# A change to a kernel

A Trainium2 kernel in raw Bass. Each change is traced through the code before it is run; then its result is given, and at the end why.

## The inputs

From the reference program:

~~~python
kernel_name = 'mk_cond_seq_d1_seqx_r2_8b4419'
_drawn_inputs = setup_inputs
def setup_inputs(seed: int=0):
    np.random.seed(seed)
    _w = jnp.asarray
    def _rec_inputs():
        import jax
        import jax.numpy as jnp
        _rk = jax.random.key(seed)
        x = -0.0003929 + 0.9999 * jax.random.normal(jax.random.fold_in(_rk, 1), (4, 1024, 512), jnp.float32)
        _lenS = 1024 - jax.random.randint(jax.random.fold_in(_rk, 7), (4,), 0, max(1, 1024 // 4) + 1, jnp.int32)
        _lenS2 = 1024 - jax.random.randint(jax.random.fold_in(_rk, 8), (4,), 0, max(1, 1024 // 4) + 1, jnp.int32)
        cond_256 = -0.0209273 + 1.04763 * jax.random.normal(jax.random.fold_in(_rk, 11), (4, 128), jnp.float32)
        return (x, cond_256)
    x, cond_256 = _rec_inputs()
    def _L0_cond_setup():
        import jax, jax.numpy as jnp
        import numpy as np
        EPS = 1e-06
        def act_quant(x):
            scale = 127.0 / jnp.clip(jnp.max(jnp.abs(x), axis=-1, keepdims=True), 1e-05, None)
            return jnp.clip(jnp.round(x * scale), -128.0, 127.0) / scale
        def weight_quant(w):
            scale = 1.0 / jnp.clip(jnp.mean(jnp.abs(w)), 1e-05, None)
            return jnp.clip(jnp.round(w * scale), -1.0, 1.0) / scale
        key = jax.random.key(seed)
        k0, k1, k2, k3, k4 = jax.random.split(key, 5)
        B, S, D, FF, C = (4, 2048, 512, 2048, 128)
        return {'x': jax.random.normal(k0, (B, S, D), jnp.float32), 'cond': jax.random.normal(k1, (B, C), jnp.float32), 'norm_w': jax.random.normal(k2, (D, C), jnp.float32) * 0.02, 'up_w': jax.random.normal(k3, (2 * FF, D), jnp.float32) * 0.02, 'down_w': jax.random.normal(k4, (D, FF), jnp.float32) * 0.02}
    _L0_cond_all = _L0_cond_setup()
    _L0_cond_in = {k: v for k, v in _L0_cond_all.items() if k in ('norm_w', 'up_w', 'down_w')}
    del _L0_cond_all
    return {'x': x, 'cond_256': cond_256, 'L0_cond_norm_w': _L0_cond_in['norm_w'], 'L0_cond_up_w': _L0_cond_in['up_w'], 'L0_cond_down_w': _L0_cond_in['down_w']}
def setup_inputs(seed=0):
    import zlib
    import numpy as np
    out = dict(_drawn_inputs(seed))
    spreads = {}
    factors = {}
    for name, (base, spread) in spreads.items():
        noise = np.random.default_rng([zlib.crc32(name.encode()), seed]).standard_normal(out[name].shape)
        drawn = base * np.exp(spread * noise) if base else spread * noise
        out[name] = jnp.asarray(drawn.astype(out[name].dtype))
    for name, factor in factors.items():
        out[name] = (out[name] * factor).astype(out[name].dtype)
    return out
~~~

## The kernel

This version passes the check below. Parts that the changes do not touch are left out, as marked.

~~~python
import math
from contextlib import ExitStack
import concourse.bass as bass
from concourse import mybir
P = 128
ALU = mybir.AluOpType
ACT = mybir.ActivationFunctionType
F32 = mybir.dt.float32
I32 = mybir.dt.int32
FP16 = mybir.dt.float16
BF16 = mybir.dt.bfloat16
AX = mybir.AxisListType
# ... lines 13 to 20 left out
OA21 = -1
OA22, OA11, OA12, OS3, OS1, OS2, OS4 = range(7)
XB11, XT1, XT2, XT3, XB21, XB22, XN4, XB12 = range(8)
NOP = 7
# ... lines 25 to 33 left out
):
    T, D = x_rows.shape
    NB, _, cols = x_cols.shape
    C, B = cond_t.shape
    J = up_t.shape[0]
    KT = D // P
    TB = T // NB
    HB = TB // 2
    TT = TB // P
    WJ = 2 * KT * P
    WO = NOP * 2 * P
    WA = 4 * 2 * P
    WS = 4 * 2 * P
    WL = WA + WS
    PAD = 2 * P
    XO = NOP * 2 * HB
    PER_B = NB // B
    DC = WJ // D
# ... lines 52 to 75 stand in the diff
    def made_at(c, k):
        return made_before(c) + made(c).index(k) + 1
    Q_ORDER = [*range(2, J), 0, 1]
# ... lines 79 to 84 stand in the diff
        def sb(name, shape, dt):
            return ctx.enter_context(nc.sbuf_tensor(name, shape, dt))
        def sem(name):
            return ctx.enter_context(nc.semaphore(name))
        lo_dram = nc.dram_tensor("w_lo_dram", [J, P, WL], FP16, kind="Internal").ap()
        w_hi = sb("w_hi", [P, PAD + J * WO], FP16)
        w_lo = sb("w_lo", [P, LS * WL], FP16)
        w_unscale = sb("w_unscale", [P, J], F32)
        dw = sb("dw", [P, J * D], BF16)
        sums = sb("sums", [P, 2 * WS], F32)
        xt = sb("xt", [P, KT, TB], F32)
        xs = sb("xs", [P, 2, D], F32)
        res = sb("res", [P, 2, D], F32)
        ta = sb("ta", [P, 2, HB], F32)
        tb = sb("tb", [P, 2, HB], F32)
# ... lines 100 to 102 left out
        p5 = sb("p5", [P, 2, HB], F32)
        h = sb("h", [P, (J + 2) * TB], F32)
# ... lines 105 to 114 stand in the diff
                    *[xt[:, k, :] for k in range(KT)]]
        cond_sb = p5[:, 0, 0:B]
# ... lines 117 to 124 left out
        sumsq = sb("sumsq", [P, TT], F32)
        ms = sb("ms", [P, TT], F32)
        rs = sb("rs", [P, TT], F32)
        rs_t = sb("rs_t", [P, TT], F32)
        row_max = sb("row_max", [P, TT], F32)
        row_rec = sb("row_rec", [P, TT], F32)
        row_scale = sb("row_scale", [P, TT], F32)
        dequant = sb("dequant", [P, 2, TT], F32)
        d_sums = sb("d_sums", [P, ND], F32)
        d_sum = sb("d_sum", [P, 1], F32)
        d_one = sb("d_one", [P, 1], F32)
        d_total = sb("d_total", [P, 1], F32)
        d_mean = sb("d_mean", [P, 1], F32)
        d_scale = sb("d_scale", [P, 1], F32)
        ident = sb("ident", [P, P], F32)
        ps_v = ctx.enter_context(nc.psum_tensor("ps_v", [P, NV, TB], F32))
        ps_g = ctx.enter_context(nc.psum_tensor("ps_g", [P, NG, TB], F32))
        ps_y = ctx.enter_context(nc.psum_tensor("ps_y", [P, 2, TB], F32))
# ... lines 143 to 145 left out
        up_loaded = [sem(f"up_loaded{k}") for k in range(RS)]
        sum_loaded = [sem("sum_loaded0"), sem("sum_loaded1")]
        down_sum_loaded = [sem(f"down_sum_loaded{k}") for k in range(4)]
# ... lines 149 to 161 stand in the diff
        cs_scaled = sem("cs_scaled")
        cs_peak = sem("cs_peak")
# ... lines 164 to 170 left out
        s_step = sem("s_step")
        w_hi_ready = sem("w_hi_ready")
# ... lines 173 to 179 stand in the diff
        d_step = sem("d_step")
        d_scale_ready = sem("d_scale_ready")
        d_pass = sem("d_pass")
        dw_ready = sem("dw_ready")
        sumsq_first = sem("sumsq_first")
        sumsq_ready = sem("sumsq_ready")
# ... lines 186 to 189 left out
        t_ready = sem("t_ready")
        x_hi_ready = sem("x_hi_ready")
        x_lo_ready = sem("x_lo_ready")
# ... lines 193 to 198 left out
        val_ready = sem("val_ready")
# ... lines 200 to 212 left out
        q_act_ready = sem("q_act_ready")
        y_ready = sem("y_ready")
# ... lines 215 to 227 stand in the diff
            return {
                XB11: xt[:, 0:2, 0:HB],
                XB12: xt[:, 0:2, HB:TB],
                XT1: ta[:],
                XT2: tb[:],
                XT3: xt[:, 0:2, HB:TB],
                XB21: xt[:, 2:4, 0:HB],
                XB22: xt[:, 2:4, HB:TB],
# ... lines 236 to 254 stand in the diff
            def load_up(j):
                if j >= RS:
                    sp.wait_ge(w_ready, j - RS + 1)
                sp.dma_start(raw[j % RS], up_t[j]).then_inc(up_loaded[j % RS], 16)
            def store_lo(j):
                sp.wait_ge(w_ready, j + 1)
                sp.dma_start(lo_dram[j][:, 0:WA], w_lo[:, (j % LS) * WL:(j % LS) * WL + WA]).then_inc(lo_stored[j % LS], 16)
# ... lines 262 to 268 stand in the diff
                stored, _ = sum_store(k)
                sp.wait_ge(ws_ready, k + 1)
                sp.dma_start(lo_dram[k][:, WA:WL], sum_tile(k)).then_inc(stored, 16)
            def load_lo(n):
                j = n % J
                sp.wait_ge(val_ready, n - LS + 1)
# ... lines 275 to 282 stand in the diff
                        sp.wait_ge(stored, count)
                    sp.dma_start(w_lo[:, at + PAD:at + WL], lo_dram[j][:, PAD:WL]).then_inc(lo_loaded[n % LS], 16)
                else:
# ... lines 286 to 299 stand in the diff
                c, i = divmod(NB * TT - 6 + k, TT)
                sp.dma_start(res_late[k], x_rows[c][:, i * D:(i + 1) * D]).then_inc(late_loaded[k], 16)
            def store_late(k):
                u = NB * TT - 6 + k
                c, i = divmod(u, TT)
                sp.wait_ge(y_done, u + 1)
                sp.dma_start(out[c][:, i * D:(i + 1) * D], res_late[k]).then_inc(late_stored, 16)
            def load_res(c, i):
                u = y_tile(c, i)
                if u >= 2:
                    sp.wait_ge(y_stored[u % 2], 16 * (u // 2))
                else:
                    sp.wait_ge(dw_ready, J)
                sp.dma_start(res[:, u % 2, :], x_rows[c][:, i * D:(i + 1) * D]).then_inc(res_loaded[u % 2], 16)
            def store_y(c, i):
                u = y_tile(c, i)
                sp.wait_ge(y_done, u + 1)
                sp.dma_start(out[c][:, i * D:(i + 1) * D], res[:, u % 2, :]).then_inc(y_stored[u % 2], 16)
            def load_down_sum(k):
                if k >= 4:
# ... lines 320 to 327 stand in the diff
            sp.dma_start(cond_sb, cond_t).then_inc(consts_loaded, 16)
            sp.dma_start(norm_sb, norm_t).then_inc(consts_loaded, 16)
            sp.dma_start(xs_first, x_rows[0]).then_inc(xs_first_loaded, 16)
            load_up(0)
# ... lines 332 to 339 stand in the diff
                    if j + RS < J:
                        load_up(j + RS)
# ... lines 342 to 367 stand in the diff
                    store_y(b - 2, j)
                if b == NB - 1 and j in (4, 5, 6):
                    if j == 4:
                        sp.wait_ge(x_lo_ready, made_before(NB))
# ... lines 372 to 379 left out
            for half in range(2):
                sp.wait_ge(y_done, NB * TT + half)
                sp.dma_start(out[NB - 1][:, (TT - 1) * D + half * D // 2:(TT - 1) * D + (half + 1) * D // 2],
                             res_late[5][:, half * D // 2:(half + 1) * D // 2]).then_inc(late_stored, 16)
            for k in range(2):
                sp.wait_ge(y_stored[k], (NB * TT - 6) // 2 * 16)
            sp.wait_ge(late_stored, 7 * 16)
        @block.tensor
        def _(pe):
            met = set()
            def product(n, op, xop, bank, half, start=False):
                b, j = divmod(n, J)
                if (b, xop) not in met:
                    met.add((b, xop))
                    pe.wait_ge(x_hi_ready, made_at(b, xop))
                    pe.wait_ge(x_lo_ready, made_at(b, xop))
# ... lines 396 to 403 stand in the diff
                    pe.matmul(to, w_hi[:, wh:wh + P], hi, start=start and kt == 0, stop=False, skip_group_check=True)
                    pe.matmul(to, w_hi[:, wh:wh + P], lo, start=False, stop=False, skip_group_check=True)
                    last = pe.matmul(to, w_lo[:, wl:wl + P], hi, start=False, stop=(kt == 1), skip_group_check=True)
                return last
            def direct_first(n):
                b, j = divmod(n, J)
                if b == 0:
# ... lines 411 to 417 stand in the diff
                product(n, OA21, XB12, ps_v[:, n % NV, :], 1)
                if n >= NG:
                    pe.wait_ge(g_ready, n - NG + 1)
                product(n, OA11, XB11, ps_g[:, n % NG, :], 0, start=True)
                product(n, OA11, XB12, ps_g[:, n % NG, :], 1)
            def direct_second(n):
                product(n, OA12, XB21, ps_g[:, n % NG, :], 0)
                product(n, OA12, XB22, ps_g[:, n % NG, :], 1).then_inc(gate_ready, 1)
                product(n, OA22, XB21, ps_v[:, n % NV, :], 0)
                product(n, OA22, XB22, ps_v[:, n % NV, :], 1).then_inc(val_ready, 1)
            def first_pair(n):
                pe.wait_ge(lo_loaded[n % LS], 16 * ((n - J) // LS + 1))
                if n < 3 * J:
                    pe.wait_ge(ws_ready, n % J + 1)
# ... lines 432 to 435 left out
                product(n, OS1, XT1, bank, 1).then_inc(pair_ready, 1)
            def second(n):
                pe.wait_ge(pair_copied, 2 * (sevens(n) + 1))
                product(n, OS2, XT2, ps_v[:, n % NV, :], 0).then_inc(u2_ready, 1)
            def third(n):
                pe.wait_ge(g_seeded, sevens(n) + 1)
                product(n, OS3, XT3, ps_v[:, n % NV, :], 0).then_inc(u3_ready, 1)
            def gates(n):
                bank = ps_g[:, n % NG, :]
                product(n, OA12, XB21, bank, 0)
                product(n, OS4, XB22, bank, 1).then_inc(gate_ready, 1)
            def fourth(n):
                pe.wait_ge(v2_ready, sevens(n) + 1)
                product(n, OA22, XN4, ps_v[:, n % NV, :], 0).then_inc(val_ready, 1)
            def turn(k, column):
                return pe.transpose(ps_y[:, 1, k * P:(k + 1) * P], column.to_broadcast([P, P]), ident[:])
            def turn_peak(j):
# ... lines 453 to 455 left out
                turn(j % 2, peak[:, j % 2:j % 2 + 1]).then_inc(w_rows, 1)
# ... lines 457 to 495 left out
            turn(2, peak[:, 2:3]).then_inc(cs_rows, 1)
# ... lines 497 to 500 left out
            for n in range(NJ + 1):
# ... lines 502 to 505 left out
                elif n < NJ:
# ... lines 507 to 515 left out
                    direct_second(n)
                if b == 0 and j + 2 < J:
# ... lines 518 to 526 stand in the diff
                    if n == spread_rs_at(c):
                        spread_rs(c)
# ... lines 529 to 539 left out
            banks = [ps_v[:, 0, :], ps_v[:, 1, :], ps_v[:, 2, :], ps_g[:, 0, 0:D // 2], ps_g[:, 1, 0:D // 2]]
            def last_down(j, i):
                first, end = (0, D) if i < TT - 1 else (0, D // 2) if i == TT - 1 else (D // 2, D)
# ... lines 543 to 561 left out
        def _(act):
            def copies(n):
                act.wait_ge(pair_ready, sevens(n) + 1)
                act.wait_ge(g_ready, n - NG + 1)
                act.copy(ps_g[:, n % NG, 0:HB], ps_v[:, n % NV, 0:HB]).then_inc(pair_copied, 1)
                if sevens(n) >= 2:
                    act.wait_ge(v2_ready, sevens(n) - 1)
                act.copy(p5[:, sevens(n) % 2, :], ps_v[:, n % NV, HB:TB]).then_inc(pair_copied, 1)
            def gelu(n):
                act.wait_ge(gate_ready, n + 1)
                if n < J:
                    act.wait_ge(w_unscaled, n + 1)
                if n >= 3:
                    act.wait_ge(h_max_ready, n - 2)
                act.activation(g[:, n % 3, :], ps_g[:, n % NG, :], ACT.Gelu,
                               scale=w_unscale[:, n % J:n % J + 1]).then_inc(g_ready, 1)
            def absolute(n):
                b, j = divmod(n, J)
                at = h_home(b, j) * TB
                act.wait_ge(h_ready, n + 1)
                act.activation(g[:, n % 3, :], h[:, at:at + TB], ACT.Abs).then_inc(h_abs_ready, 1)
# ... lines 583 to 595 stand in the diff
                    act.wait_ge(xn_ready, c * KT + 2)
# ... lines 597 to 633 stand in the diff
                act.activation(dw[:, k * D:(k + 1) * D], down_raw[k % 6], ACT.Copy, bias=-ROUND).then_inc(dw_ready, 1)
            square(0, 0)
            square(0, 1)
            weight_bound(0)
            weight_bound(1)
            weight_high(0)
            high(0, XB11)
            high(0, XB12)
            high(0, XB21)
            high(0, XB22)
            for n in range(NJ + 2):
# ... lines 645 to 676 stand in the diff
                if 1 <= b < NB - 1:
                    if j == 2:
                        high(b + 1, XB11)
                        high(b + 1, XT1)
                        high(b + 1, XT2)
                        high(b + 1, XT3)
# ... lines 683 to 700 stand in the diff
                act.activation(h[:, at:at + TB], h[:, at:at + TB], ACT.Copy, bias=ROUND).then_inc(round_step, 1)
                act.wait_ge(round_step, (j + 1) // 2)
# ... lines 703 to 705 left out
        def _(pool):
            pool.memset(ident[:], 0.0).then_inc(ident_ready, 1)
            pool.wait_ge(ident_ready, 1)
            pool.affine_select(out=ident[:], in_=ident[:], compare_op=ALU.not_equal, fill=1.0, base=0,
                               pattern=[[-1, P]], channel_multiplier=1).then_inc(ident_ready, 1)
            def sum_weights(k):
                a21, a22, a11, a12 = [sums[:, (k % 2) * WS + i * 2 * P:(k % 2) * WS + (i + 1) * 2 * P] for i in range(4)]
                pool.wait_ge(sum_loaded[k % 2], (k // 2 + 1) * 16)
                pool.tensor_tensor(a22, a21, a22, ALU.add).then_inc(s_step, 1)
                pool.wait_ge(s_step, 4 * k + 1)
                pool.tensor_tensor(a21, a11, a21, ALU.subtract).then_inc(s_step, 1)
                pool.wait_ge(s_step, 4 * k + 2)
                pool.tensor_tensor(a11, a22, a11, ALU.subtract).then_inc(s_step, 1)
                pool.wait_ge(s_step, 4 * k + 3)
                pool.tensor_tensor(a12, a12, a11, ALU.subtract).then_inc(s_step, 1)
# ... lines 721 to 730 left out
            def quantize_down(k):
                part = down_raw[k % 6]
                pool.wait_ge(down_loaded[k % 6], (k // 6 + 1) * 16)
                pool.tensor_scalar(part, part, d_scale[:], ROUND, ALU.mult, ALU.add).then_inc(d_pass, 1)
                pool.wait_ge(d_pass, 2 * k + 1)
                pool.tensor_scalar(part, part, ROUND + 1.0, ROUND - 1.0, ALU.min, ALU.max).then_inc(d_pass, 1)
# ... lines 737 to 754 stand in the diff
                a, p = peak_all[:, slot:slot + 1], p2[:, slot:slot + 1]
                dve.wait_ge(step, count)
                dve.tensor_scalar(p.bitcast(I32), a.bitcast(I32), EXPONENT, None, ALU.bitwise_and).then_inc(step, 1)
                dve.wait_ge(step, count + 1)
                return dve.tensor_scalar(scale.bitcast(I32), p.bitcast(I32), -1.0,
                                         float((254 << 23) + int(math.log2(top)) * (1 << 23)), ALU.mult, ALU.add)
            def weight_scale(j):
                slot = j % 2
                dve.wait_ge(w_rows, j + 1)
                dve.tensor_reduce(peak_all[:, slot:slot + 1], ps_y[:, 1, slot * P:(slot + 1) * P], AX.X,
# ... lines 765 to 768 left out
            def weight_low(j):
                dve.wait_ge(w_scaled, j + 1)
                dve.wait_ge(w_hi_ready, j + 1)
                if j >= LS:
                    dve.wait_ge(val_ready, j - LS + 1)
                    dve.wait_ge(lo_stored[j % LS], 16 * (j // LS))
                dve.scalar_tensor_tensor(out=w_lo[:, (j % LS) * WL:(j % LS) * WL + WA], in0=raw[j % RS],
                                         scalar=w_scale[:, j:j + 1], in1=w_hi[:, wb(j) - PAD:wb(j) - PAD + WA],
# ... lines 777 to 788 stand in the diff
                                         scalar=w_scale[:, k:k + 1], in1=w_hi[:, wb(k) + WA - PAD:wb(k) + WO],
                                         op0=ALU.mult, op1=ALU.subtract).then_inc(ws_ready, 1)
            def rsqrt(c):
                base = c * RS_STEPS
                if c == 0:
                    dve.wait_ge(sumsq_first, TT)
                else:
                    dve.wait_ge(sumsq_ready, c * TT)
                if c >= 1:
                    dve.wait_ge(rs_rows, c)
                dve.tensor_scalar(ms[:], sumsq[:], 1.0 / D, EPS, ALU.mult, ALU.add).then_inc(rs_step, 1)
# ... lines 800 to 803 left out
                dve.tensor_scalar(rs[:].bitcast(I32), rs_t[:].bitcast(I32), -1.0, float(RSQRT_SEED),
                                  ALU.mult, ALU.add).then_inc(rs_step, 1)
                dve.wait_ge(rs_step, base + 3)
                for k in range(3):
# ... lines 808 to 812 left out
                    last = dve.scalar_tensor_tensor(out=rs[:], in0=rs_t[:], scalar=1.5, in1=rs[:],
                                                    op0=ALU.add, op1=ALU.mult)
# ... lines 815 to 819 left out
            def norm(c, kt):
                dve.wait_ge(rs_rows, c + 1)
                dve.wait_ge(xt_loaded, (c + 1) * 16)
                at = kt * B + c // PER_B
# ... lines 824 to 830 stand in the diff
                elif k == XT2:
                    dve.wait_ge(xn_ready, c * KT + 4)
                    dve.wait_ge(t_ready, before + 1)
# ... lines 834 to 841 stand in the diff
                    dve.wait_ge(t_ready, before + 2)
                    dve.wait_ge(x_lo_ready, made_at(c, XT1))
                    dve.tensor_tensor(ta[:], xt[:, 2:4, 0:HB], tb[:], ALU.subtract).then_inc(t_ready, 1)
            def low(c, k):
                at = x_at(c, k)
                dve.wait_ge(x_hi_ready, made_at(c, k))
                dve.tensor_tensor(x_lo[:, at:at + 2 * HB].rearrange("p (a n) -> p a n", a=2), operand(k),
                                  x_hi[:, at:at + 2 * HB].rearrange("p (a n) -> p a n", a=2),
                                  ALU.subtract).then_inc(x_lo_ready, 1)
            def seed_gate(n):
                dve.wait_ge(u2_ready, sevens(n) + 1)
                dve.tensor_tensor(ps_g[:, n % NG, HB:TB], ps_v[:, n % NV, 0:HB], p5[:, sevens(n) % 2, :],
                                  ALU.add).then_inc(g_seeded, 1)
            def second_val(n):
                dve.wait_ge(u3_ready, sevens(n) + 1)
                dve.tensor_tensor(ps_v[:, n % NV, HB:TB], ps_v[:, n % NV, 0:HB], p5[:, sevens(n) % 2, :],
                                  ALU.add).then_inc(v2_ready, 1)
            def hidden(n):
                b, j = divmod(n, J)
                at = h_home(b, j) * TB
                dve.wait_ge(val_ready, n + 1)
# ... lines 863 to 890 left out
            def row_dequant(b):
                if b == 0:
                    dve.wait_ge(d_step, 5)
# ... lines 894 to 899 left out
            def rounded(b, j, to):
                at = h_home(b, j) * TB
                dve.wait_ge(scaled_ready, b * J + (Q_AT[j] if b < NB - 1 else j) + 1)
                if 1 <= b < NB - 1:
                    dve.wait_ge(y_ready, b * TT)
                dve.tensor_scalar(to[:, j * TB:(j + 1) * TB], h[:, at:at + TB], ROUND, ROUND, ALU.add,
                                  ALU.subtract).then_inc(q_ready, 1)
            def residual(b, i, bank):
# ... lines 908 to 917 left out
                dve.scalar_tensor_tensor(out=tile, in0=bank, scalar=dequant[:, b % 2, i:i + 1],
                                         in1=tile, op0=ALU.mult, op1=ALU.add).then_inc(y_done, 1)
            dve.wait_ge(cs_matmul, 1)
            dve.tensor_scalar(cs_raw, ps_y[:, 0, 0:KT * B], 1.0, None, ALU.add).then_inc(cs_step, 1)
            dve.wait_ge(cs_step, 1)
            dve.tensor_reduce(peak[:, 2:3], cs_raw, AX.X, ALU.max, apply_absolute_value=True).then_inc(cs_peak, 1)
            dve.wait_ge(cs_rows, 1)
            dve.tensor_reduce(peak_all[:, 2:3], ps_y[:, 1, 2 * P:3 * P], AX.X, ALU.max).then_inc(cs_step, 1)
# ... lines 926 to 932 left out
            for i in range(2, TT):
                tile = xs_first[:, i * D:(i + 1) * D]
                dve.wait_ge(xs_first_loaded, 16)
                dve.scalar_tensor_tensor(out=tile, in0=tile, scalar=1.0, in1=tile, op0=ALU.mult, op1=ALU.mult,
                                         accum_out=sumsq[:, i:i + 1]).then_inc(sumsq_first, 1)
# ... lines 938 to 940 left out
            norm(0, 0)
            norm(0, 1)
            weight_low(0)
            low(0, XB11)
            low(0, XB12)
            norm(0, 2)
            norm(0, 3)
            low(0, XB21)
            low(0, XB22)
            for n in range(NJ + 2):
# ... lines 951 to 953 left out
                if b == 0 and j + 1 < J:
                    weight_scale(j + 1)
# ... lines 956 to 966 stand in the diff
                    peak_of(n - 2)
                if b >= 2 and j < 4 and n < NJ:
                    residual(b - 2, j, ps_y[:, j % 2, :])
# ... lines 970 to 974 left out
                    scaled(b - 1, t)
                if n < NJ and in_seven(n):
# ... lines 977 to 1021 stand in the diff
                    dve.wait_ge(d_step, 4)
                    dve.tensor_scalar(d_mean[:], d_total[:], 1.0 / (J * P * D), CLIP, ALU.mult,
                                      ALU.max).then_inc(d_step, 1)
                    dve.wait_ge(d_step, 5)
                    dve.reciprocal(d_scale[:], d_mean[:]).then_inc(d_scale_ready, 1)
# ... lines 1027 to 1033 stand in the diff
                        difference(b + 1, XT1)
                        difference(b + 1, XT2)
                        low(b + 1, XB11)
                        difference(b + 1, XT3)
# ... lines 1038 to 1047 stand in the diff
            residual(NB - 2, 0, ps_y[:, 0, :])
            row_scales(NB - 1)
            row_dequant(NB - 1)
            residual(NB - 2, 1, ps_y[:, 1, :])
# ... lines 1052 to 1055 left out
            residual(NB - 2, 2, ps_y[:, 0, :])
            residual(NB - 2, 3, ps_y[:, 1, :])
            for i in range(TT - 1):
                residual(NB - 1, i, ps_v[:, i, :])
            dve.wait_ge(late_loaded[5], 16)
            for half in range(2):
                cols = slice(half * D // 2, (half + 1) * D // 2)
                dve.wait_ge(y_ready, NB * TT + half)
                dve.scalar_tensor_tensor(out=res_late[5][:, cols], in0=ps_g[:, half, 0:D // 2],
                                         scalar=dequant[:, (NB - 1) % 2, TT - 1:TT], in1=res_late[5][:, cols],
                                         op0=ALU.mult, op1=ALU.add).then_inc(y_done, 1)
def kernel(x, cond_256, L0_cond_norm_w, L0_cond_up_w, L0_cond_down_w):
# ... lines 1068 to 1072 left out
    up, down = _np.asarray(L0_cond_up_w), _np.asarray(L0_cond_down_w)
    S0, S1, D = x.shape
    FF = down.shape[1]
    TB, KT, J = 512, D // 128, FF // 128
# ... lines 1077 to 1095 left out
~~~

## The check

Each version is built for the chip and then run in the instruction-level simulator with its race detector on. The run must end, and the outputs must be finite and agree with the reference within bounds. A version can fail by a data race, a semaphore race, a deadlock, NaN or inf, wrong values, a read of memory that it has not written, or a refusal by the build. The simulator fills memory that was never written with NaN and refuses most reads of bytes that still belong to an earlier tile.

## Change 1, to the kernel above

~~~diff
--- before.py
+++ after.py
@@ -52,24 +52,20 @@
     ND = J // DC
     NJ = NB * J
     LS = 4
-    RS = 3
+    RS = 4
     NV = 3
     NG = 2
     assert C == P and TB == 512 and D == 512 and cols == KT * TB and J == 16 and WJ == DC * D and NB == 8
     x_rows = x_rows.rearrange("(b p i) d -> b p (i d)", p=P, i=TT)
     out = out.rearrange("(b p i) d -> b p (i d)", p=P, i=TT)
-    S_TILES = 10
-    SUM_AT = (3, 5, 6, 8, 9, 11, 12, 14, 17, 19, 31, 32, 35, 36, 39, 40)
-    SUM_EARLY = 8
+    SUM_AT = (24, 25, 26, 27, 28, 30, 31, 32, 33, 35, 36, 37, 38, 39, 40, 41)
     def in_seven(n):
-        return n >= 2 * J or J <= n < J + S_TILES
+        return n >= 2 * J
     def sevens(n):
-        return n - 2 * J + S_TILES if n >= 2 * J else min(max(n - J, 0), S_TILES)
+        return n - 2 * J
     def made(c):
-        if c == 0:
+        if c < 2:
             return (XB11, XB12, XB21, XB22)
-        if c == 1:
-            return (XB11, XB12, XT1, XT2, XT3, XB21, XB22, XN4)
         return (XB11, XT1, XT2, XT3, XB21, XB22, XN4)
     def made_before(c):
         return sum(len(made(k)) for k in range(c))
@@ -79,6 +75,9 @@
     Q_AT = {j: k for k, j in enumerate(Q_ORDER)}
     Q_FIRST = 3
     Q_COUNT = (2, 1, 1) * 4
+    D_AT = 10
+    LOAD_DOWN_AT = (10, 10, 10, 10, 10, 10, 14, 15, 16, 17, 17, 18, 19, 19, 20, 20)
+    LOW_DOWN_AT = (13, 14, 15, 16, 16, 17, 18, 18, 19, 19, 20, 20, 21, 21, 22, 22)
     def h_home(b, j):
         return J + j if j < 2 and b % 2 == 1 else j
     with ExitStack() as ctx:
@@ -105,10 +104,11 @@
         h_max = sb("h_max", [P, TB], F32)
         q = sb("q", [P, J * TB], BF16)
         raw = [q[:, k * 4 * TB:(k + 1) * 4 * TB].bitcast(F32) for k in range(RS)]
-        junk = [q[:, 12 * TB + k * WJ:12 * TB + (k + 1) * WJ] for k in range(2)]
         down_sum_raw = [dw[:, k * 2 * WJ:(k + 1) * 2 * WJ].bitcast(F32) for k in range(4)]
         down_raw = [res[:, 0, :], res[:, 1, :], *[sums[:, k * D:(k + 1) * D] for k in range(4)]]
         xs_first = h[:, 8 * TB:12 * TB]
+        xs_second = h[:, 12 * TB:16 * TB]
+        xs_third = h[:, 16 * TB:18 * TB]
         q_last = w_hi[:, 0:J * TB].bitcast(BF16)
         norm_sb = ta[:].rearrange("p a n -> p (a n)")
         res_late = [ta[:].rearrange("p a n -> p (a n)"), tb[:].rearrange("p a n -> p (a n)"),
@@ -149,13 +149,15 @@
         down_loaded = [sem(f"down_loaded{k}") for k in range(6)]
         xt_loaded = sem("xt_loaded")
         xs_first_loaded = sem("xs_first_loaded")
+        xs_second_loaded = sem("xs_second_loaded")
+        xs_third_loaded = sem("xs_third_loaded")
         xs_loaded = [sem("xs_loaded0"), sem("xs_loaded1")]
         res_loaded = [sem("res_loaded0"), sem("res_loaded1")]
         y_stored = [sem("y_stored0"), sem("y_stored1")]
         late_loaded = [sem(f"late_loaded{k}") for k in range(6)]
         late_stored = sem("late_stored")
         lo_stored = [sem(f"lo_stored{k}") for k in range(LS)]
-        sum_stored = [sem(f"sum_stored{k}") for k in range(LS + 2)]
+        sum_stored = [sem(f"sum_stored{k}") for k in range(2)]
         lo_loaded = [sem(f"lo_loaded{k}") for k in range(LS)]
         cs_matmul = sem("cs_matmul")
         cs_step = sem("cs_step")
@@ -173,7 +175,6 @@
         ws_hi_ready = sem("ws_hi_ready")
         w_ready = sem("w_ready")
         ws_ready = sem("ws_ready")
-        a21_kept = sem("a21_kept")
         d_summed = sem("d_summed")
         d_sum_ready = sem("d_sum_ready")
         d_rows = sem("d_rows")
@@ -215,13 +216,13 @@
         y_done = sem("y_done")
         RS_STEPS = 11
         def spread_rs_at(c):
-            return J // 2 + 1 if c == 1 else (c - 1) * J
+            return {1: 6, 2: J - 1}.get(c, (c - 1) * J)
         def rsqrt_at(c):
-            return {1: 8, 2: 14, 3: J + 12, 4: 2 * J + 15}.get(c, (c - 2) * J + 11)
+            return {1: 5, 2: 14, 3: J + 12, 4: 2 * J + 15}.get(c, (c - 2) * J + 11)
         def squares_at(c, i):
-            return {1: 3, 2: 10, 3: J + 8, 4: 2 * J + 11}.get(c, (c - 2) * J + 6) + i
+            return {1: 1, 2: 9, 3: J + 8, 4: 2 * J + 11}.get(c, (c - 2) * J + 6) + i
         def xs_tile(c, i):
-            return (c - 1) * TT + i
+            return (c - 2) * TT + i - 2
         def y_tile(c, i):
             return c * TT + i
         def operand(k):
@@ -236,19 +237,13 @@
                 XN4: ta[:],
             }[k]
         def x_at(c, k):
-            if k == XB12:
-                return (XT1 if c == 0 else XN4) * 2 * HB
-            return ((c % 2) * NOP + k) * 2 * HB
+            return ((c % 2) * NOP + (XT1 if k == XB12 else k)) * 2 * HB
         def wb(j):
             return PAD + j * WO
         def sum_tile(k):
-            if k < SUM_EARLY:
-                return w_lo[:, (k % LS) * WL + WA:(k % LS + 1) * WL]
             return xs[:, k % 2, :].bitcast(FP16)
         def sum_store(k):
-            if k < SUM_EARLY:
-                return sum_stored[k % LS], 16 * (k // LS + 1)
-            return sum_stored[LS + k % 2], 16 * ((k - SUM_EARLY) // 2 + 1)
+            return sum_stored[k % 2], 16 * (k // 2 + 1)
         block = ctx.enter_context(nc.Block())
         @block.sync
         def _(sp):
@@ -262,7 +257,7 @@
             def load_sum(k):
                 if k >= 2:
                     sp.wait_ge(ws_ready, k - 1)
-                if k >= S_TILES:
+                else:
                     sp.wait_ge(dw_ready, J)
                 sp.dma_start(sums[:, (k % 2) * WS:(k % 2 + 1) * WS], up_t[k]).then_inc(sum_loaded[k % 2], 16)
             def store_sum(k):
@@ -275,8 +270,6 @@
                 at = (n % LS) * WL
                 if n < 3 * J:
                     sp.wait_ge(lo_stored[j % LS], 16 * (j // LS + 1))
-                if n < J + LS:
-                    sp.wait_ge(sum_stored[n % LS], 16 * (SUM_EARLY // LS))
                 if in_seven(n):
                     if n < 3 * J:
                         stored, count = sum_store(j)
@@ -286,14 +279,14 @@
                     sp.dma_start(w_lo[:, at:at + WA], lo_dram[j][:, 0:WA]).then_inc(lo_loaded[n % LS], 16)
             def load_xt(c):
                 if c >= 1:
-                    sp.wait_ge(x_lo_ready, made_before(c) - (1 if c >= 2 else 0))
+                    sp.wait_ge(x_lo_ready, made_before(c) - (1 if c >= 3 else 0))
                 sp.dma_start(xt[:].rearrange("p k n -> p (k n)"), x_cols[c]).then_inc(xt_loaded, 16)
             def load_xs(c, i):
                 t = xs_tile(c, i)
                 if t >= 2:
-                    sp.wait_ge(sumsq_ready, t - 1)
-                if c in (3, 4) and i < 2:
-                    stored, count = sum_store((SUM_EARLY if c == 3 else J - 2) + t % 2)
+                    sp.wait_ge(sumsq_ready, TT + t + 1)
+                if c == 4 and i < 2:
+                    stored, count = sum_store(J - 2 + t % 2)
                     sp.wait_ge(stored, count)
                 sp.dma_start(xs[:, t % 2, :], x_rows[c][:, i * D:(i + 1) * D]).then_inc(xs_loaded[t % 2], 16)
             def load_late(k):
@@ -320,8 +313,8 @@
                     sp.wait_ge(d_summed, k - 3)
                 sp.dma_start(down_sum_raw[k % 4], down_t[:, k * WJ:(k + 1) * WJ]).then_inc(down_sum_loaded[k % 4], 16)
             def load_down(k):
-                if 2 <= k < 6:
-                    sp.wait_ge(ws_ready, S_TILES)
+                if k < 2:
+                    sp.wait_ge(d_summed, ND)
                 if k >= 6:
                     sp.wait_ge(dw_ready, k - 5)
                 sp.dma_start(down_raw[k % 6], down_t[:, k * D:(k + 1) * D]).then_inc(down_loaded[k % 6], 16)
@@ -332,8 +325,8 @@
             load_xt(0)
             load_up(1)
             load_up(2)
-            load_xs(1, 0)
-            load_xs(1, 1)
+            load_up(3)
+            sp.dma_start(xs_second, x_rows[1]).then_inc(xs_second_loaded, 16)
             for n in range(NJ):
                 b, j = divmod(n, J)
                 if b == 0:
@@ -342,26 +335,31 @@
                     store_lo(j)
                     if j == 1:
                         load_xt(1)
-                    if 9 <= j < 13:
-                        load_down_sum(j - 9)
+                    if j == 3:
+                        sp.dma_start(xs_third, x_rows[2][:, 0:2 * D]).then_inc(xs_third_loaded, 16)
+                        load_xs(2, 2)
+                        load_xs(2, 3)
                 for k in range(J):
-                    if n == max(SUM_AT[k] - (3 if k < S_TILES else 2), 0):
+                    if n == SUM_AT[k] - 2:
                         load_sum(k)
                     if n == SUM_AT[k] + 2:
                         store_sum(k)
-                if J - 2 <= n < J + 2:
-                    load_down_sum(n - J + 6)
+                for k in range(ND):
+                    if n == (1 if k < 4 else k - 1):
+                        load_down_sum(k)
                 for k in range(J):
-                    if n == (J + 2 if k < 2 else J + 5 if k < 6 else J + 3 + k // 2):
+                    if n == LOAD_DOWN_AT[k]:
                         load_down(k)
-                if j == 0 and 1 <= b < NB - 1:
+                if n == J - 2:
+                    load_xt(2)
+                if j == 0 and 2 <= b < NB - 1:
                     load_xt(b + 1)
-                for c in range(1, NB):
+                for c in range(3, NB):
                     for i in range(TT):
-                        if xs_tile(c, i) >= 2 and n == squares_at(c, i) - 1:
+                        if n == squares_at(c, i) - 1:
                             load_xs(c, i)
-                if b >= 1 and j in (13, 14):
-                    load_res(b - 1, j - 13)
+                if b >= 1 and j in (14, 15):
+                    load_res(b - 1, j - 14)
                 if b >= 2 and j < 4:
                     if j in (1, 2):
                         load_res(b - 2, j + 1)
@@ -396,8 +394,6 @@
                 to = bank[:, half * HB:(half + 1) * HB]
                 for kt in range(2):
                     wh = wb(j) + (op * 2 + kt) * P
-                    if n == J + S_TILES and op == OA21:
-                        wh = kt * P
                     wl = (n % LS) * WL + PAD + (op * 2 + kt) * P
                     xa = x_at(b, xop) + kt * HB
                     hi, lo = x_hi[:, xa:xa + HB], x_lo[:, xa:xa + HB]
@@ -411,7 +407,6 @@
                     pe.wait_ge(w_ready, j + 1)
                 else:
                     pe.wait_ge(lo_loaded[n % LS], 16 * ((n - J) // LS + 1))
-                    pe.wait_ge(a21_kept, 1)
                 if n >= NV:
                     pe.wait_ge(h_ready, n - NV + 1)
                 product(n, OA21, XB11, ps_v[:, n % NV, :], 0, start=True)
@@ -518,9 +513,9 @@
                     turn_peak(j + 2)
                 if n == NJ:
                     break
-                if n == J + 3:
+                if n == D_AT:
                     pe.wait_ge(d_sum_ready, 1)
-                    turn(3, d_sum[:]).then_inc(d_rows, 1)
+                    pe.transpose(ps_y[:, 0, 0:P], d_sum[:].to_broadcast([P, P]), ident[:]).then_inc(d_rows, 1)
                 if 1 <= b and j == 2:
                     spread_scale(b - 1)
                 for c in range(1, NB):
@@ -583,13 +578,20 @@
             def square(c, i):
                 if i == 0 and c >= 1:
                     act.wait_ge(rs_ready, c)
+                done = sumsq_first if c == 0 else sumsq_ready
                 if c == 0:
                     act.wait_ge(xs_first_loaded, 16)
-                    tile, done = xs_first[:, i * D:(i + 1) * D], sumsq_first
+                    tile = xs_first[:, i * D:(i + 1) * D]
+                elif c == 1:
+                    act.wait_ge(xs_second_loaded, 16)
+                    tile = xs_second[:, i * D:(i + 1) * D]
+                elif c == 2 and i < 2:
+                    act.wait_ge(xs_third_loaded, 16)
+                    tile = xs_third[:, i * D:(i + 1) * D]
                 else:
                     t = xs_tile(c, i)
                     act.wait_ge(xs_loaded[t % 2], 16 * (t // 2 + 1))
-                    tile, done = xs[:, t % 2, :], sumsq_ready
+                    tile = xs[:, t % 2, :]
                 act.activation(tile, tile, ACT.Square, accum_out=sumsq[:, i:i + 1]).then_inc(done, 1)
             def high(c, k):
                 if k in (XB11, XB12):
@@ -597,37 +599,31 @@
                 elif k in (XB21, XB22):
                     act.wait_ge(xn_ready, c * KT + 4)
                 else:
-                    act.wait_ge(t_ready, (c - 1) * 4 + {XT1: 1, XT2: 2, XT3: 3, XN4: 4}[k])
+                    act.wait_ge(t_ready, (c - 2) * 4 + {XT1: 1, XT2: 2, XT3: 3, XN4: 4}[k])
                 if c >= 2:
-                    act.wait_ge(val_ready, 2 * J if (c, k) == (2, XN4) else (c - 1) * J)
+                    act.wait_ge(val_ready, (c - 1) * J)
                 at = x_at(c, k)
                 act.copy(x_hi[:, at:at + 2 * HB].rearrange("p (a n) -> p a n", a=2), operand(k)).then_inc(x_hi_ready, 1)
             def weight_bound(j):
                 act.wait_ge(up_loaded[j % RS], (j // RS + 1) * 16)
                 if j >= 2:
                     act.wait_ge(w_rows, j - 1)
-                act.activation(junk[j % 2], raw[j % RS], ACT.Abs,
+                act.activation(w_hi[:, wb(j) - PAD:wb(j) - PAD + WA].bitcast(BF16), raw[j % RS], ACT.Abs,
                                accum_out=peak[:, j % 2:j % 2 + 1]).then_inc(w_peak, 1)
             def weight_high(j):
                 act.wait_ge(w_scaled, j + 1)
                 act.activation(w_hi[:, wb(j) - PAD:wb(j) - PAD + WA], raw[j % RS], ACT.Copy,
                                scale=w_scale[:, j:j + 1]).then_inc(w_hi_ready, 1)
-            def keep_a21():
-                act.wait_ge(val_ready, 1)
-                act.wait_ge(w_hi_ready, S_TILES + 1)
-                act.copy(w_hi[:, 0:PAD], w_hi[:, wb(S_TILES) - PAD:wb(S_TILES)]).then_inc(a21_kept, 1)
             def sum_high(k):
-                if k == S_TILES - 1:
-                    act.wait_ge(a21_kept, 1)
                 act.wait_ge(s_step, 4 * (k + 1))
-                act.wait_ge(val_ready, k + 2 if k < S_TILES else J + min(k + 2, J))
+                act.wait_ge(val_ready, J + min(k + 2, J))
                 act.activation(w_hi[:, wb(k) + WA - PAD:wb(k) + WO], sums[:, (k % 2) * WS:(k % 2 + 1) * WS], ACT.Copy,
                                scale=w_scale[:, k:k + 1]).then_inc(ws_hi_ready, 1)
             def sum_down(k):
                 act.wait_ge(down_sum_loaded[k % 4], (k // 4 + 1) * 16)
                 if k >= 2:
                     act.wait_ge(d_summed, k - 1)
-                act.activation(junk[k % 2], down_sum_raw[k % 4], ACT.Abs,
+                act.activation(res[:, k % 2, :].bitcast(BF16), down_sum_raw[k % 4], ACT.Abs,
                                accum_out=d_sums[:, k:k + 1]).then_inc(d_summed, 1)
             def low_down(k):
                 act.wait_ge(d_pass, 2 * k + 2)
@@ -645,32 +641,24 @@
                 b, j = divmod(n, J)
                 if n < NJ and in_seven(n):
                     copies(n)
-                if b == 0 and n >= 1:
-                    gelu(n - 1)
+                if b == 0:
+                    if j + 1 < J:
+                        weight_high(j + 1)
+                    if j + 2 < J:
+                        weight_bound(j + 2)
+                    if n >= 1:
+                        gelu(n - 1)
                 if n >= 2:
                     absolute(n - 2)
                 if 1 <= n < NJ + 1 and b >= 1:
                     gelu(n - 1)
                 if b == 0:
-                    if j + 1 < J:
-                        weight_high(j + 1)
-                    if j + 2 < J:
-                        weight_bound(j + 2)
-                    if j == 12:
+                    if j == 9:
                         high(1, XB11)
                         high(1, XB12)
-                        high(1, XT1)
-                        high(1, XT2)
-                    if j == 13:
-                        high(1, XT3)
+                    if j == 10:
                         high(1, XB21)
-                    if j == 14:
                         high(1, XB22)
-                        high(1, XN4)
-                if n == 2 * J:
-                    high(2, XN4)
-                if n == J:
-                    keep_a21()
                 for k in range(J):
                     if n == SUM_AT[k]:
                         sum_high(k)
@@ -683,18 +671,16 @@
                     if j == 3:
                         high(b + 1, XB21)
                         high(b + 1, XB22)
-                        if b >= 2:
-                            high(b + 1, XN4)
+                        high(b + 1, XN4)
                 for c in range(1, NB):
                     for i in range(TT):
                         if n == squares_at(c, i):
                             square(c, i)
-                if J + 5 <= n < J + 13:
-                    low_down(2 * (n - J - 5))
-                    low_down(2 * (n - J - 5) + 1)
-                if J - 2 <= n < J + 2:
-                    sum_down(2 * (n - J + 2))
-                    sum_down(2 * (n - J + 2) + 1)
+                if 1 <= n < 1 + ND:
+                    sum_down(n - 1)
+                for k in range(J):
+                    if n == LOW_DOWN_AT[k]:
+                        low_down(k)
             for j in range(1, J, 2):
                 at = h_home(NB - 1, j) * TB
                 act.wait_ge(scaled_ready, (NB - 1) * J + j + 1)
@@ -737,18 +723,19 @@
             weight_clamp(0)
             weight_clamp(1)
             weight_unscale(0)
-            for n in range(SUM_AT[-1]):
+            for n in range(J):
                 if n + 1 < J:
                     weight_unscale(n + 1)
                 if n + 2 < J:
                     weight_clamp(n + 2)
-                for k in range(J):
-                    if n + 1 == SUM_AT[k]:
-                        sum_weights(k)
-                if n == J + 4:
+                if n == D_AT + 1:
                     pool.wait_ge(d_scale_ready, 1)
-                    for k in range(J):
-                        quantize_down(k)
+                if D_AT + 1 <= n:
+                    quantize_down(n - D_AT - 1)
+            for k in range(J - D_AT - 1, J):
+                quantize_down(k)
+            for k in range(J):
+                sum_weights(k)
         @block.vector
         def _(dve):
             def power_of_two(slot, step, count, top, scale):
@@ -777,12 +764,8 @@
                                          op0=ALU.mult, op1=ALU.subtract).then_inc(w_ready, 1)
             def sum_low(k):
                 dve.wait_ge(ws_hi_ready, k + 1)
-                if LS <= k < SUM_EARLY:
-                    stored, count = sum_store(k - LS)
-                    dve.wait_ge(stored, count)
-                if k >= SUM_EARLY:
-                    dve.wait_ge(sumsq_ready, 2 * TT if k < S_TILES else 3 * TT)
-                if k >= SUM_EARLY + 2:
+                dve.wait_ge(sumsq_ready, 2 * TT if k < 2 else 3 * TT)
+                if k >= 2:
                     stored, count = sum_store(k - 2)
                     dve.wait_ge(stored, count)
                 dve.scalar_tensor_tensor(out=sum_tile(k), in0=sums[:, (k % 2) * WS:(k % 2 + 1) * WS],
@@ -824,7 +807,7 @@
                 dve.scalar_tensor_tensor(out=xt[:, kt, :], in0=xt[:, kt, :], scalar=cs[:, at:at + 1], in1=ps_m[:],
                                          op0=ALU.mult, op1=ALU.mult).then_inc(xn_ready, 1)
             def difference(c, k):
-                before = (c - 1) * 4
+                before = (c - 2) * 4
                 if k == XT1:
                     dve.wait_ge(xn_ready, c * KT + 2)
                     dve.tensor_tensor(ta[:], xt[:, 0:2, HB:TB], xt[:, 0:2, 0:HB], ALU.subtract).then_inc(t_ready, 1)
@@ -834,8 +817,6 @@
                     dve.tensor_tensor(tb[:], xt[:, 2:4, HB:TB], ta[:], ALU.subtract).then_inc(t_ready, 1)
                 elif k == XT3:
                     dve.wait_ge(t_ready, before + 1)
-                    if c == 1:
-                        dve.wait_ge(x_lo_ready, made_at(c, XB12))
                     dve.tensor_tensor(xt[:, 0:2, HB:TB], xt[:, 2:4, HB:TB], xt[:, 0:2, HB:TB],
                                       ALU.subtract).then_inc(t_ready, 1)
                 else:
@@ -956,11 +937,20 @@
                 if n >= 2:
                     hidden(n - 2)
                 if b == 0:
-                    for k in range(J):
-                        if n == SUM_AT[k] + 1:
-                            sum_low(k)
                     if j + 1 < J:
                         weight_low(j + 1)
+                    if j == 7:
+                        norm(1, 0)
+                        norm(1, 1)
+                    if j == 8:
+                        norm(1, 2)
+                        norm(1, 3)
+                    if j == 10:
+                        low(1, XB11)
+                        low(1, XB12)
+                    if j == 11:
+                        low(1, XB21)
+                        low(1, XB22)
                 if 1 <= n < NJ + 1 and in_seven(n - 1):
                     second_val(n - 1)
                 if n >= 2:
@@ -977,45 +967,20 @@
                     seed_gate(n)
                 for t in tiles:
                     rounded(b - 1, t, q)
-                if b == 0:
-                    if j == 10:
-                        norm(1, 0)
-                        norm(1, 1)
-                    if j == 11:
-                        norm(1, 2)
-                        norm(1, 3)
-                    if j == 12:
-                        difference(1, XT1)
-                        difference(1, XT2)
-                        low(1, XB11)
-                        low(1, XB12)
-                    if j == 13:
-                        difference(1, XT3)
-                        low(1, XT1)
-                    if j == 14:
-                        difference(1, XN4)
-                        low(1, XT2)
-                        low(1, XT3)
-                    if j == 15:
-                        low(1, XB21)
-                        low(1, XB22)
-                        low(1, XN4)
-                if n == 2 * J:
-                    low(2, XN4)
                 for k in range(J):
-                    if b >= 1 and n == SUM_AT[k] + 1:
+                    if n == SUM_AT[k] + 1:
                         sum_low(k)
-                if b == 1 and j == 2:
+                if n == D_AT:
                     dve.wait_ge(d_summed, ND)
                     dve.tensor_reduce(d_sum[:], d_sums[:], AX.X, ALU.add).then_inc(d_sum_ready, 1)
-                if b == 1 and j == 4:
+                if n == D_AT + 1:
                     dve.wait_ge(d_rows, 1)
-                    dve.tensor_copy(d_one[:], ps_y[:, 1, 3 * P:3 * P + 1]).then_inc(d_step, 1)
+                    dve.tensor_copy(d_one[:], ps_y[:, 0, 0:1]).then_inc(d_step, 1)
                     dve.wait_ge(d_step, 1)
-                    dve.tensor_scalar(ps_y[:, 1, 3 * P:4 * P], ps_y[:, 1, 3 * P:4 * P], d_one[:], None,
+                    dve.tensor_scalar(ps_y[:, 0, 0:P], ps_y[:, 0, 0:P], d_one[:], None,
                                       ALU.subtract).then_inc(d_step, 1)
                     dve.wait_ge(d_step, 2)
-                    dve.tensor_reduce(d_total[:], ps_y[:, 1, 3 * P:4 * P], AX.X, ALU.add).then_inc(d_step, 1)
+                    dve.tensor_reduce(d_total[:], ps_y[:, 0, 0:P], AX.X, ALU.add).then_inc(d_step, 1)
                     dve.wait_ge(d_step, 3)
                     dve.scalar_tensor_tensor(out=d_total[:], in0=d_one[:], scalar=float(P), in1=d_total[:],
                                              op0=ALU.mult, op1=ALU.add).then_inc(d_step, 1)
@@ -1027,7 +992,7 @@
                 if 1 <= b < NB and j == 5:
                     row_dequant(b - 1)
                 if 1 <= b < NB - 1:
-                    if j == 1:
+                    if j == (0 if b == 1 else 1):
                         for kt in range(KT):
                             norm(b + 1, kt)
                     if j == 2:
@@ -1038,10 +1003,8 @@
                         low(b + 1, XT1)
                         difference(b + 1, XN4)
                     if j == 15:
-                        for k in (XT2, XT3, XB21, XB22):
+                        for k in (XT2, XT3, XB21, XB22, XN4):
                             low(b + 1, k)
-                        if b >= 2:
-                            low(b + 1, XN4)
                 for c in range(1, NB):
                     if n == rsqrt_at(c):
                         rsqrt(c)
~~~

### Trace

1. The hunks, in order.
- Constants: RS 3→4. S_TILES and SUM_EARLY go. SUM_AT becomes 24..41. `in_seven` is n >= 2J, and `made(1)` has four entries.
- New D_AT, LOAD_DOWN_AT and LOW_DOWN_AT.
- Buffers: `junk` goes. `xs_second` is h[12TB:16TB], `xs_third` is h[16TB:18TB].
- Semaphores: two added, `sum_stored` cut to 2, `a21_kept` gone.
- Schedules: spread_rs_at, rsqrt_at, squares_at, and xs_tile = (c-2)*TT+i-2.
- x_at, sum_tile (always `xs`) and sum_store.
- SP: load_sum, load_lo, load_xt, load_xs, load_down and their trips.
- PE: A21 copy dropped; the d_sum turn goes to ps_y bank 0 at n=10.
- ACT: square sources, high, weight_bound output in w_hi, sum_down output in res, loop order.
- Pool: all quantize_down before all sum_weights.
- DVE: sum_low waits, difference index, norm/low(1) trips, d_sum at n=10 and 11.

2. RS=4. raw[k] spans q[k*2048:(k+1)*2048], so four fill q's 8192 columns. load_up(4) waits `w_ready` 1, which is weight_low(0), after weight_high(0). The last reader of raw[3] is weight_low(15) at DVE trip 14. The first `rounded` into q comes later on DVE. Closed, since `hidden(15)` ahead of it waits `val_ready` 16, and PE waits `w_ready` 16 before that product.

3. weight_bound output: w_hi[j*WO : j*WO+1024] as BF16, against 1024 fp32 inputs; shapes match. weight_high(j) rewrites it only after `act.wait_ge(w_scaled, j + 1)`, which follows the peak. Products of block j-1 in direct form reach wb(j-1)+768 = (j-1)*WO+1024, below j*WO. No overlap.

4. A21 loss: sum_high(k) writes up to wb(k)+WO = wb(k+1), covering A21 of block k+1. Its last direct reader is n=J+k+1, and the wait is `val_ready, J + min(k + 2, J)`. For k=0 this is 18, for k=15 it is 32. That covers all direct readers, and seven-form products name no OA21.

5. h as staging: square(1,i) runs at ACT trips 1..4 on h[12..16); hidden(12) is at DVE trip 14. square(2,0..1) runs at 9, 10 on h[16..18); hidden(16) is at trip 18. The body of hidden past its val_ready wait is left out, but val_ready 13 needs `g_ready` 11 through direct_first(12), from gelu(10) at ACT trip 11, after trip 4. It closes for both.

6. Down path: load_down_sum(4) at SP trip 3 waits d_summed 1, from ACT trip 1. sum_down(7) is at trip 8. DVE trip 10 reduces; PE trip 10 waits `d_sum_ready`; DVE trip 11 makes d_scale; Pool trip 11 starts quantize_down(0); ACT trip 13 runs low_down(0). load_down(6) at SP 14 waits dw_ready 1 (ACT 13); load_down(10) at 17 waits 5 (low_down(4) at 16); load_down(15) at 20 waits 10 (low_down(9) at 19). Every producer is one trip earlier. No cycle.

7. Bank 0 of ps_y at n=10: weight turns use bank 1, and the printed cs read of bank 0 was in the prologue. Moving d_sum to bank 0 keeps it off the bank that turn_peak is writing, which matters since the PSUM page of the Trainium skill makes collision a matter of bank and quadrant.

8. xs numbering. xs_tile(2,2)=0, (2,3)=1, (3,0)=2, (3,1)=3, (3,2)=4, (3,3)=5. For t=2, `sp.wait_ge(sumsq_ready, TT + t + 1)` gives 7: four of c=1 plus three of c=2, so tile 0 has been squared. The slot count against squares is right. Does it also hold against sum_tile, which now uses xs for every k?

9. Timetable of xs around n=24. squares_at(3,i) = 24+i, so SP issues load_xs(3,i) at trips 23, 24, 25, 26, into slots 0, 1, 0, 1. Sum tiles: sum_low(0) at DVE 25 writes slot 0, sum_low(1) at DVE 26 writes slot 1, sum_low(2) at DVE 27 writes slot 0. store_sum(0) is at SP 26, store_sum(1) at SP 27. So tiles of c=3 and sums 0 and 1 share slots in the same trips. The old guard for c=3 is gone: the text is now `if c == 4 and i < 2`.

10. Slot 0 by hand. SP 24: load_sum(2) waits ws_ready 1, so sum_low(0) has written slot 0. SP 25: load_sum(3) waits ws_ready 2, then load_xs(3,2), t=4, waits sumsq_ready 9 and issues a DMA write into xs[:,0,:]. It has no wait on sum_stored[0]. SP 26: the k=0 branch runs store_sum(0): `sp.wait_ge(ws_ready, k + 1)`, value 1, already met, then a DMA reads sum_tile(0) = xs[:,0,:]. Nothing there waits for xs_loaded[0] to reach 48. Both DMAs come from SP, and the DMA page states that two DMAs on one queue are not ordered without the completion semaphore. The write of t=4 and the read of sum 0 are unordered, and the sum would be replaced by x rows even when they happen to fall in order.

11. Could another wait order them? The only visible consumer of that load is square(3,2), at ACT trip 26. store_sum waits only ws_ready 1. A load_lo at SP 26 would wait a val_ready; its trip is left out. Even val_ready 27 needs g_ready 25, from gelu(24) at ACT 25, ahead of square(3,2). No order arises.

12. sum_low(0) against t=2: it waits sumsq_ready 8, which does not include square(3,0) (count 9), and ws_hi_ready 1, whose sum_high(0) stands before square(3,0) in ACT 24. The body of peak_of is left out and may order it. This one stays open; step 10 does not need it.

13. A later cycle too. At SP 26 the k loop reaches k=4: load_sum(4) waits ws_ready 3, i.e. sum_low(2). sum_low(2) waits `sumsq_ready` 3*TT = 12, whose last increment is square(3,3). That needs load_xs(3,3), which SP issues in trip 26 after load_sum(4). SP waits for DVE, DVE for ACT, ACT for SP: a deadlock. It stands after store_sum(0) in SP's own order, since k=0 precedes k=4.

14. Remaining places, briefly: load_xt(2) at SP 14 waits x_lo_ready 8, given by DVE trip 11. load_sum(0) at SP 22 waits dw_ready 16, given by ACT 22. Neither blocks.

15. Weighing: two faults hold on every schedule. The unordered pair of SP DMAs on xs slot 0 (load of tile (3,2), store of sum 0) is issued before the cycle on load_sum(4) stops the run. The detector should report the race first; the hang is the next most likely result.

Verdict before the run: it fails with a data race (chance of passing: 3 in 100).

### Result

The version failed with a data race.

~~~text
RaceCondition: Single-core race (core 0)
READ(xs) without proper synchronization with prior op WRITE(xs) that updates xs_loaded0 to 48, but this READ only waited on xs_loaded0 >= 32. Both are SDMA packets (numbered per (queue, engine) ring, over the whole run, in the order their producers registered them): prior is packets on HWDGE queue of SP (qSPDynamicHW) engines 0,1,2,3,4,5,6,7,8,9,10,11,12,13,14,15 (#84 on engine 0); current is packets on HWDGE queue of SP (qSPDynamicHW) engines 0,1,2,3,4,5,6,7,8,9,10,11,12,13,14,15 (#86 on engine 0): same ring (engine 0), but no packet from #84 up to (not including) #86 carries DMB, and a bit o [cut]
Prior Instruction I-213 :  SP DMACopy wait:S[sumsq_ready]>=9 out=[dt.float32@xs_set:[[1024, 128], [1, 512]]] in=[dt.float32@in_x_rows_dram_set+787456:[[2048, 128], [1, 512]]] queue=qSPDynamicHW mode=Copy oob_is_err=True cce_op=AluOpType.bypass single_packet=False ant_dge_precooked=True  update:S[xs_loaded0]+=16
Current Instruction I-218 :  SP DMACopy wait:S[ws_ready]>=1 out=[dt.float16@w_lo_dram_set+1024:[[2048, 128], [1, 1024]]] in=[dt.float16@xs_set:[[2048, 128], [1, 1024]]] queue=qSPDynamicHW mode=Copy oob_is_err=True cce_op=AluOpType.bypass single_packet=False ant_dge_precooked=True  update:S[sum_stored0]+=16
~~~

## Trying a fix

Step 10 found it: I-213, waiting `sumsq_ready` 9, is load_xs(3, 2), raising `xs_loaded0` to 48; I-218, waiting `ws_ready` 1, is store_sum(0), covered only for 32. The message is cut after "a bit o". Steps 12 and 13 share its root.

~~~diff
--- before.py
+++ after.py
@@ -221,5 +221,5 @@
             return {1: 5, 2: 14, 3: J + 12, 4: 2 * J + 15}.get(c, (c - 2) * J + 11)
         def squares_at(c, i):
-            return {1: 1, 2: 9, 3: J + 8, 4: 2 * J + 11}.get(c, (c - 2) * J + 6) + i
+            return {1: 1, 2: 9, 3: J + 4, 4: 2 * J + 11}.get(c, (c - 2) * J + 6) + i
         def xs_tile(c, i):
             return (c - 2) * TT + i - 2
@@ -765,5 +765,5 @@
             def sum_low(k):
                 dve.wait_ge(ws_hi_ready, k + 1)
-                dve.wait_ge(sumsq_ready, 2 * TT if k < 2 else 3 * TT)
+                dve.wait_ge(sumsq_ready, 3 * TT)
                 if k >= 2:
                     stored, count = sum_store(k - 2)
~~~

The c=3 loads move to SP trips 19 to 22 and their squares to ACT 20 to 23, before sum_low(0) at DVE 25. Its wait for 12 orders every c=3 load and square before any sum, and the cycle at load_sum(4) goes. load_sum(0) at SP 22 needs low_down(15) at ACT 22, which needs only earlier loads. The chief risk is a fault hidden after SP 26, such as one resting on left-out load_lo trips. Chance of passing: 82 in 100.

The patched version passed the check.

The run ends with outputs within bounds and no race or deadlock; the patched version was not run on a chip. It cures the sharing: the c = 3 tiles are squared before a sum enters `xs`. It gives up the c = 3 places at trips 24 to 27 and the first two sums' looser wait. Slot 0 needs only 11, so 12 is one more than `sum_low(0)` requires. No run tested either hunk alone. No other place needs mending: the c = 4 loads keep their `sum_store` wait.

## Why change 1 failed

The DMA page of the Trainium skill gives the rule: within one queue of one engine, a read after an earlier write is not ordered, so the completion semaphore must order it. Before the change, `if c in (3, 4) and i < 2` held the c = 3 loads behind the stores of sums 8 and 9, and the sums from k = 10 waited for 3·TT.

A chip would be harmed: x rows can overwrite sum 0 before it is stored, giving wrong weights in `lo_dram` (not run).

The trace in hindsight. The trace's verdict was right, and step 10 decided it, with the pair of DMAs that the run reports.

Step 6 is false in "Every producer is one trip earlier". `load_down_sum(4)` at SP trip 3 waits on `sum_down(0)` at ACT trip 1, two earlier, and the PE turn at trip 10 waits on DVE trip 10. Its finding of no cycle stands.

Steps 5, 11 and 12 touched left-out lines. The first result confirms step 11's lack of order. The repaired wait of 12 removes step 12's doubt about t = 2.

The cycle of step 13 recounts correctly, but the race was reported first and no run showed it. The patched version lacks it: `load_xs(3, 3)` is issued at SP trip 22, before `load_sum(4)` at 26.

To carry over. When a staging buffer gains a second kind of tenant, or a guard between its tenants is dropped, list every load, write and store of each slot by trip. Require that the next tenant's write is ordered after the earlier tenant's last read. Require a wait where a read follows a DMA write issued by SP, since issue order on one queue does not order it.
